# A change to a kernel

A Trainium2 kernel in raw Bass. Each change is traced through the code before it is run; then its result is given, and at the end why.

## The inputs

From the reference program:

~~~python
kernel_name = 'mk_macaron_d1_jaxref_r8_3c3bdf'
~~~

The reference program's inputs, by name, type and shape:

~~~text
L0_attn_x: float32 [1, 1024, 256]
L0_attn_Wq: float32 [256, 256]
L0_attn_bq: float32 [256]
L0_attn_Wk: float32 [256, 64]
L0_attn_bk: float32 [64]
L0_attn_Wv: float32 [256, 64]
L0_attn_bv: float32 [64]
L0_attn_Wo: float32 [256, 256]
L0_attn_bo: float32 [256]
L0_ffn_gate_w: float32 [16, 256]
L0_ffn_sgate_w: float32 [1, 256]
L0_ffn_w13: float32 [16, 352, 256]
L0_ffn_w2: float32 [16, 256, 176]
L0_ffn_shared_gate_up_w: float32 [1408, 256]
L0_ffn_shared_down_w: float32 [256, 704]
~~~

## The kernel

This version passes the check below. Parts that the changes do not touch are left out, as marked.

~~~python
import concourse.bass as bass
from concourse import mybir
from contextlib import ExitStack
F32, F16, BF16, I32 = mybir.dt.float32, mybir.dt.float16, mybir.dt.bfloat16, mybir.dt.int32
ALU, ACT, AX = mybir.AluOpType, mybir.ActivationFunctionType, mybir.AxisListType
P = 128
T, D = 1024, 256
TT = T // P
KC = D // P
NE, FE, FS = 16, 176, 704
TOPK = 4
FEXP = NE * FE
MX = FEXP // P
MT = -(-(FEXP + FS) // P)
FR = FEXP + FS - (MT - 1) * P
assert 2 * FR == P
NS = MT - MX
NX = T * 4 // P + NE - 1
FB = FE - P
WGU = 2 * KC * FE
WE_N = 2 * WGU + 4 * D
OFF_A, OFF_B = 2 * WGU, 2 * WGU + 2 * D
NST = 4
CAP = T + P
XR = D + NE + 2
NG_E = 4
WC = 3 * D
NG = NE + 1
# ... lines 29 to 34 stand in the diff
QKV = QW + 2 * KW
ROW = 32
GLO = P // ROW
GHI = NKV // GLO
EPS = 1e-5
WS = 64.0
NEG = -1.0e30
SCALE = HD ** -0.5
RING = 3
# ... lines 44 to 49 stand in the diff
    streams = [[], [], [], []]
    for t in range(-2, TT + 1):
        streams[1] += [("sp", t)] * (0 <= t < TT) + [("pj", t + 2)] * (t + 2 < TT) + [("kx", t - 1)] * (t >= 1)
    k, late = 0, []
    for i, t in enumerate(ORDER):
        streams[0].append(("q1", i))
        for h in range(NH):
# ... lines 57 to 69 left out
    for i, t in enumerate(ORDER):
        for g in range(GHI):
            for kt in range(t + 1):
                streams[3] += [("st", n, pair, 2 * i + g, g, kt, i) for pair in range(2)]
                if last:
                    streams[3].append(("pv",) + last)
                    if last[3] == ORDER[last[4]]:
# ... lines 77 to 82 left out
    def work(e):
        kind, t = e[0], e[1]
        if kind == "va":
            return [(DVE, 3.2)], []
        if kind == "pj":
            return [(PE, 1.0), (DVE, 1.2), (POOL, 1.8)], [("sp", t - 2)]
        if kind == "sp":
            return [(ACTE, 0.9), (DVE, 0.7)], [("pj", t)]
        if kind == "kx":
            return [(PE, 0.15), (ACTE, 1.1)], [("sp", t)]
        if kind == "q1":
            return [(PE, 0.5), (ACTE, 1.0)], [("kx", ORDER[t])]
        if kind == "m":
            cols = min(4, ORDER[e[2]] + 1 - 4 * e[4]) * P
# ... lines 97 to 101 left out
        if kind == "st":
            diag = e[5] == ORDER[e[6]]
# ... lines 104 to 115 left out
    free, done, ring, events, at = [0.0] * 4, {}, [0.0] * RING, [], [0] * 4
    def start(e):
        ops, after = work(e)
        begin = free[ops[0][0]]
        for a in after:
            if a[1] < 0:
                continue
            if a not in done:
                return None
            begin = max(begin, done[a])
# ... lines 126 to 128 left out
    while any(at[i] < len(streams[i]) for i in range(4)):
        ready = [(b, i) for i in range(4) if at[i] < len(streams[i])
                 for b in [start(streams[i][at[i]])] if b is not None]
        begin, i = min(ready)
        e = streams[i][at[i]]
        at[i] += 1
# ... lines 135 to 139 left out
        done[e if e[0] != "st" else e[:3]] = now
        if e[0] == "pv" and e[4] == ORDER[e[5]]:
            done[("last_pv", e[2])] = now
        if e[0] == "st" and e[2] == 1 and e[5] == ORDER[e[6]]:
            done[("last_st", e[3])] = now
# ... lines 145 to 148 left out
def staging_jobs():
    jobs = [("S", s) for s in range(NS)]
    for g, pairs in enumerate(((0, 2, 4), (6, 8, 10), (12, 14, 16), (18, 20))):
        jobs += [("P", m) for m in pairs] + [("A", g), ("B", g)]
    return jobs + [("Q", k) for k in range(KC)]
def expert_spans(m):
    f, out = m * P, []
    while f < (m + 1) * P:
        e, i = divmod(f, FE)
        n = min(FE - i, (m + 1) * P - f)
# ... lines 159 to 161 left out
def build(nc, x_in, w_in, gate_in, qkvo_in, bias_in, rope_in, ident_in, mask_in, out):
    ctx = ExitStack()
    with ctx:
        def sb(name, shape, dt):
            return ctx.enter_context(nc.sbuf_tensor(name, shape, dt))
        def sem(name):
            return ctx.enter_context(nc.semaphore(name))
# ... lines 169 to 171 left out
        acc_dram = [[nc.dram_tensor(f"acc_dram{f}{a}", (T + P, D), F32).ap() for a in range(2)] for f in range(2)]
        x_res = sb("x_res", [P, TT, D], F32)
        xT = sb("xT", [P, 2, KC, T], F16)
        W_sh = sb("W_sh", [P, 2, NS, WC], F16)
        W_ex = sb("W_ex", [P, NE, WE_N], F16)
# ... lines 177 to 211 left out
        qaug = R2[:, :].bitcast(F16).rearrange("p (t h r) -> p t h r", t=TT, r=ROW)
        acc = R2[:, :].rearrange("p (a t d) -> p a t d", a=2, t=TT)
        prob = R1[:, 0:4096].rearrange("p (s g n) -> p s g n", s=2, g=GLO)
        kT = sb("kT", [P, NKV, T], F16)
        stage = kT[:, :, :].rearrange("p g n -> p (g n)").bitcast(F32).rearrange("p (s n) -> p s n", s=NST)
# ... lines 217 to 228 left out
        zeros = rot_b[:, 0, 0:D]
# ... lines 230 to 240 left out
        o_hl = sb("o_hl", [P, 2, D], F16)
        oTT = sb("oTT", [P, 2, KC, P], F16)
        st = sb("st", [P, TT, 6], F32)
        mv = sb("mv", [P, TT, 2], F32)
        sd = sb("sd", [P, TT], F32)
        rs = sb("rs", [P, TT], F32)
# ... lines 247 to 252 stand in the diff
        top = sb("top", [P, TT, 8], F32)
        rest = sb("rest", [P, TT, NE + TOPK], F32)
        coef = sb("coef", [P, 4], F32)
        coef_of = sb("coef_of", [P, NE], F32)
        ones = sb("ones", [P, P], F16)
        below = sb("below", [P, P], F16)
# ... lines 259 to 264 left out
        s_w = [sem(f"s_w{i}") for i in range(NST)]
# ... lines 266 to 272 left out
        s_var = sem("s_var")
        s_sd = sem("s_sd")
# ... lines 275 to 289 left out
        s_zero = [sem(f"s_zero{f}") for f in range(2)]
# ... lines 291 to 305 left out
        s_sge = sem("s_sge")
        s_he = sem("s_he")
        s_hhie = sem("s_hhie")
        s_hloe = sem("s_hloe")
        s_hp = sem("s_hp")
        s_hTe = sem("s_hTe")
# ... lines 312 to 318 stand in the diff
        s_ready = sem("s_ready")
        s_xb = sem("s_xb")
        s_vals = sem("s_vals")
        s_swap = sem("s_swap")
        s_rot = sem("s_rot")
        s_qkhi = sem("s_qkhi")
# ... lines 325 to 327 left out
        s_m = sem("s_m")
# ... lines 329 to 336 left out
        jobs = staging_jobs()
# ... lines 338 to 343 left out
        def filled(eng, e):
            eng.wait_ge(s_fill[turn[e] % RING], turn[e] // RING + 1)
            return ring_bank[turn[e] % RING]
        def taken(eng, e):
            eng.wait_ge(s_free[turn[e] % RING], turn[e] // RING + 1)
        def free_of(e):
            return s_free[turn[e] % RING]
# ... lines 351 to 357 stand in the diff
            if kind == "S":
                return [(W_sh[:, part, i, :], src[:, 0:WC])]
            if kind == "Q":
                return [(qkvo_h[:, part, i, :], src[:, 0:QKV + D])]
            if kind == "P":
                out = []
                for half in range(2):
                    tile = src[:, half * 2 * D:(half + 1) * 2 * D].rearrange("p (u k n) -> p k u n", u=2, k=KC)
                    for e, f, c, n in expert_spans(i + half):
# ... lines 367 to 375 stand in the diff
            return range(first, first + counts[2 * s + c])
        job_of_tile = {1: 21, 3: 22, 5: 23, 7: 24, 13: 25, 15: 26}
        group_jobs = [max(j for j, job in enumerate(jobs) if job == ("B", g)) + 1 for g in range(NE // NG_E)]
        block = ctx.enter_context(nc.Block())
        w_rows = w_in.rearrange("m p n -> (m p) n")[:, 2 * D:3 * D]
        def load_job(eng, j):
            kind, i = jobs[j]
            to, done = stage[:, j % NST, :], s_w[j % NST]
            if kind == "S":
                eng.dma_start(to[:, 0:WC], w_in[MX + i]).then_inc(done, 16)
            elif kind == "Q":
                eng.dma_start(to[:, 0:QKV + D], qkvo_in[:, i, :]).then_inc(done, 16)
            elif kind == "P":
                eng.dma_start(to.rearrange("p (m n) -> p m n", m=2),
                              w_in[i:i + 2, :, 0:2 * D].rearrange("m p n -> p m n")).then_inc(done, 16)
            else:
                rows = w_rows[NG_E * i * FE:NG_E * (i + 1) * FE, :].rearrange("(e f) n -> f e n", e=NG_E)
                to = to.rearrange("p (e n) -> p e n", e=NG_E)
                if kind == "A":
# ... lines 395 to 401 stand in the diff
                n = f * NX + s
                if s == 0:
                    sp.wait_ge(s_tab, f + 1)
                    sp.wait_ge(s_pad, 16 * (NE * (f + 1) + 1))
                    sp.wait_ge(s_scat, 16 * NK * (f + 1))
                if n >= 8:
                    sp.wait_ge(s_xgp, n - 7)
                    sp.wait_ge(s_add[n % 2], adds_up_to(n - 8))
                r = sp.value_load(tab_r[0:1, s:s + 1], min_val=0, max_val=NE * CAP)
                sp.dma_start(row_f[:, n % 8, :], xg_dram[bass.ds(r, P), :]).then_inc(s_xg[n % 8], 16)
            def fill_pads(f):
                sp.wait_ge(s_pad_src, f + 1)
                if f == 0:
                    sp.dma_start(xg_dram[NE * CAP:NE * CAP + P, :], pad_f).then_inc(s_pad, 16)
                sp.wait_ge(s_tab_p, f + 1)
# ... lines 417 to 432 stand in the diff
                if t == TPC - 1:
                    sp.dma_start(ident[:], ident_in).then_inc(s_const, 16)
                    sp.dma_start(gate_f[:], gate_in).then_inc(s_const, 16)
                if t >= TT - 2:
                    load_job(sp, t - TT + 2)
            for j in range(2, NST):
                load_job(sp, j)
            sp.dma_start(maskf, mask_in).then_inc(s_late, 16)
# ... lines 441 to 462 stand in the diff
                nc.gpsimd.iota(e_row[:], pattern=[[CAP, NE]], base=1, channel_multiplier=0,
                               allow_small_or_imprecise_dtypes=True)
                nc.gpsimd.iota(step128[:], pattern=[[P, TT]], base=0, channel_multiplier=0,
                               allow_small_or_imprecise_dtypes=True)
                nc.gpsimd.iota(index[:], pattern=[[1, NX + 1]], base=0, channel_multiplier=0,
                               allow_small_or_imprecise_dtypes=True)
                nc.gpsimd.memset(ones[:], 1.0)
                nc.gpsimd.memset(zeros, 0.0).then_inc(s_pool, 1)
# ... lines 471 to 473 left out
            def attention_tiles(s):
                if s == 18:
                    pool.wait_ge(s_wlo, len(jobs))
                    nc.gpsimd.memset(kT[:, 0:NKV // 2, :].rearrange("p g n -> p (g n)").bitcast(F32), 0.0)
                elif s == 24:
                    nc.gpsimd.memset(kT[:, NKV // 2:NKV, :].rearrange("p g n -> p (g n)").bitcast(F32), 0.0)
# ... lines 480 to 485 stand in the diff
                    nc.gpsimd.memset(vals[:, :, :, HD:HD + 1], 1.0).then_inc(s_ready, 1)
            def pad_rows():
                nc.gpsimd.memset(pad_f[:, 0:D + NE], 0.0)
                nc.gpsimd.iota(pad_f[:, D + NE:XR].bitcast(I32), pattern=[[0, XR - D - NE]], base=T,
                               channel_multiplier=1).then_inc(s_pad_src, 1)
            def token_numbers():
                nc.gpsimd.iota(token, pattern=[[P, TT], [0, XR - D - NE]], base=0,
# ... lines 493 to 498 stand in the diff
            def scatter(f):
                pool.wait_ge(s_token, f + 1)
                pool.wait_ge(s_slot, f + 1)
                pool.wait_ge(s_xl[0], (2 * f + 1) * TPC)
                pool.wait_ge(s_xl[1], (2 * f + 1) * TPC)
                for t in range(TT):
                    for k in range(TOPK):
                        nc.gpsimd.indirect_dma_start(
                            xg_dram, bass.IndirectOffsetOnAxis(ap=slot[:, t, k:k + 1], axis=0),
                            row_f[:, t, :], None).then_inc(s_scat, 16)
            def add_up(f, s):
# ... lines 510 to 516 stand in the diff
                    acc_dram[f][n % 2], bass.IndirectOffsetOnAxis(ap=row_i[:, n % 8, D + NE:D + NE + 1], axis=0),
                    y_sb[:, n % 4, :], None, compute_op=ALU.add).then_inc(s_add[n % 2], 16)
            constants()
            token_numbers()
            pad_rows()
            low_parts(0)
            scatter(0)
# ... lines 524 to 531 stand in the diff
                if t >= 2:
                    pool.wait_ge(s_qklo, t - 1)
                cos = rope[:, 0, t, :].unsqueeze(1).to_broadcast([P, NH + NKV, HD])
                ra = rot_a[:, t % 2, :]
                nc.gpsimd.tensor_tensor(ra.rearrange("p (h d) -> p h d", d=HD),
                                        qkv[:, t % 2, 0:QW + KW].rearrange("p (h d) -> p h d", d=HD),
                                        cos, ALU.mult).then_inc(s_pool, 1)
                pool.wait_ge(s_pool, 3 + t)
                pool.wait_ge(s_swap, t + 1)
                nc.gpsimd.tensor_tensor(ra, ra, rot_b[:, t % 2], ALU.add).then_inc(s_rot, 1)
            pool.wait_ge(s_xn, 2 * TT)
            for t in range(TT):
                nc.gpsimd.tensor_tensor(x_res[:, t, :], x_res[:, t, :], bias[:, QKV:QKV + D],
                                        ALU.add).then_inc(s_xb, 1)
# ... lines 546 to 552 left out
        def _(act):
            def weights_high(j):
                act.wait_ge(s_w[j % NST], 16 * loads_up_to(j))
                parts = job_parts(j, 0)
                for to, src in parts:
                    ins = nc.scalar.activation(to, src, ACT.Copy, scale=WS)
                ins.then_inc(s_whi, 1)
                if j >= 1 and j + NST - 1 < len(jobs):
# ... lines 561 to 570 stand in the diff
                def evacuate(t):
# ... lines 572 to 590 stand in the diff
                if n >= 1:
                    act.wait_ge(s_v[c], n)
                nc.scalar.activation(sg[0:rows, c, :], bank[c][0:rows, :], ACT.Silu,
                                     scale=1.0 / WS).then_inc(s_sg[c], 1)
            def high(f, s, c):
                n, rows = f * NS + s, FR if s == NS - 1 else P
                act.wait_ge(s_v[c], n + 1)
                if n >= 2:
                    act.wait_ge(s_y[c], n - 1)
                nc.scalar.activation(hT[0:rows, 0, s % 2, c * CH:(c + 1) * CH], v[0:rows, s % 2, c, :],
# ... lines 601 to 607 left out
            def silu_expert(n):
                act.wait_ge(s_gue, n + 1)
                if n >= 2:
                    act.wait_ge(s_he, n - 1)
                nc.scalar.activation(sg_e[:, n % 2, :], gu_bank[n % 2][:, 0:FE], ACT.Silu,
                                     scale=1.0 / WS).then_inc(s_sge, 1)
            def high_expert(n):
                act.wait_ge(s_he, n + 1)
                if n >= 2:
                    act.wait_ge(s_hp, n - 1)
# ... lines 618 to 623 stand in the diff
                        silu(f, s, c)
                        if f == 0:
                            for j in jobs_of_position(s, c):
                                weights_high(j)
                        high(f, s, c)
                for s in range(-1, NX + 2):
                    n = f * NX + s
# ... lines 631 to 641 left out
            for e in events:
                kind, t = e[0], e[1]
                if kind == "sp":
                    act.wait_ge(s_rot, t + 1)
                    if t == 0:
                        act.wait_ge(s_ready, 2)
                    q = rot_a[:, t % 2, 0:QW].rearrange("p (h d) -> p h d", d=HD).unsqueeze(2)
                    k = rot_a[:, t % 2, QW:QW + KW].rearrange("p (h d) -> p h d", d=HD).unsqueeze(2)
                    nc.scalar.activation(qaug[:, t].rearrange("p h (a d) -> p h a d", d=HD)[:, :, 0:4:2, :],
                                         q.to_broadcast([P, NH, 2, HD]), ACT.Copy)
                    nc.scalar.activation(kaug[:, t].rearrange("p h (a d) -> p h a d", d=HD)[:, :, 0:2, :],
                                         k.to_broadcast([P, NKV, 2, HD]), ACT.Copy).then_inc(s_qkhi, 1)
                elif kind == "kx":
                    ps = filled(act, e)[:, 0:P].bitcast(F16).rearrange("p (a n) -> p a n", a=GHI)
                    for g in range(GLO):
                        rows = slice(ROW * g, ROW * (g + 1))
                        ins = nc.scalar.activation(kT[rows, g:NKV:GLO, t * P:(t + 1) * P], ps[rows], ACT.Copy)
                    ins.then_inc(free_of(e), 1)
                elif kind == "q1":
# ... lines 661 to 663 left out
                elif kind == "q2":
# ... lines 665 to 667 left out
                elif kind == "st":
                    n, pair = e[1], e[2]
                    act.wait_ge(s_st, 2 * n + pair + 1)
                    if n >= 2:
                        act.wait_ge(s_pv, n - 1)
                    nc.scalar.activation(prob[:, n % 2, 2 * pair:2 * pair + 2, :].rearrange("p g n -> p (g n)"),
                                         psum[:, 1024 * pair:1024 * (pair + 1)], ACT.Exp,
                                         scale=SCALE).then_inc(s_exp, 1)
                elif kind == "o":
# ... lines 677 to 681 left out
                elif kind == "f2a":
# ... lines 683 to 685 left out
                elif kind == "f2b":
# ... lines 687 to 689 left out
            layer_norm(2)
            ffn(1)
        @block.vector
        def _(dve):
            chain = [0]
            def link(ins):
                chain[0] += 1
# ... lines 697 to 709 stand in the diff
                    link(ins)
# ... lines 711 to 739 stand in the diff
                    if t > TPC:
                        low_part(t - 1)
                low_part(TT - 1)
            def router(f):
                dve.wait_ge(s_lg, f + 1)
                link(nc.vector.tensor_scalar(lg[:], bank[6][:, 0:TT * NG].rearrange("p (t e) -> p t e", t=TT),
                                             1.0 / WS, None, ALU.mult))
                link(nc.vector.tensor_reduce(mx[:], lg[:, :, 0:NE], axis=AX.X, op=ALU.max))
                nc.vector.tensor_tensor(lg[:, :, 0:NE], lg[:, :, 0:NE],
                                        mx[:, :].unsqueeze(2).to_broadcast([P, TT, NE]), ALU.subtract)
# ... lines 750 to 752 left out
                nc.vector.tensor_reduce(den[:, :, 0:1], ex[:, :, 0:NE], axis=AX.X, op=ALU.add)
                link(nc.vector.tensor_scalar(den[:, :, 1:2], ex[:, :, NE:NG], 1.0, None, ALU.add))
                link(nc.vector.reciprocal(rden[:], den[:]))
                link(nc.vector.tensor_tensor(pr[:, :, 0:NE], ex[:, :, 0:NE],
                                             rden[:, :, 0:1].to_broadcast([P, TT, NE]), ALU.mult))
                for t in range(TT):
                    ins = nc.vector.max(top[:, t, :], pr[:, t, :])
                link(ins)
                link(nc.vector.memset(top[:, :, TOPK:8], -1.0))
# ... lines 762 to 764 left out
                link(ins)
# ... lines 766 to 770 left out
                link(nc.vector.tensor_scalar(rden[:, :, 1], rden[:, :, 1], 0.5 / WS, None, ALU.mult))
            def chosen(keys, offset):
                at = rank[:, 0:TT * NE].rearrange("p (t e) -> p t e", t=TT)
                link(nc.vector.tensor_tensor(keys, at, offset.unsqueeze(1).to_broadcast([P, TT, NE]), ALU.add))
                link(nc.vector.scalar_tensor_tensor(out=keys, in0=rest[:, :, 0:NE], scalar=0.0, in1=keys,
                                                    op0=ALU.is_lt, op1=ALU.mult))
            def slots(f):
# ... lines 778 to 786 left out
                link(ins)
                nc.vector.tensor_scalar(slot[:], key8[:, :, 0:TOPK], -1.0, None, ALU.add).then_inc(s_slot, 1)
            def tables(f, piece):
                count, nx = rank[:, TT * NE:(TT + 1) * NE], NX + 1
                numbers = index[:].unsqueeze(2).to_broadcast([P, nx, NE])
                if piece == 1:
                    link(nc.vector.tensor_scalar(tab_f[:, 3, 0:NE], e_row[0:1], -1.0, None, ALU.add))
                    nc.vector.tensor_tensor(tab_p, tab_f[:, 3, 0:NE], count[0:1], ALU.add).then_inc(s_tab_p, 1)
                    link(nc.vector.tensor_tensor(over, count.unsqueeze(2).to_broadcast([P, NE, TT]),
                                                 step128[:].unsqueeze(1).to_broadcast([P, NE, TT]), ALU.is_gt))
                    link(nc.vector.tensor_reduce(tiles_e, over, axis=AX.X, op=ALU.add))
                    link(nc.vector.tensor_scalar(tiles_e, tiles_e, 1.0, None, ALU.max))
                    link(nc.vector.tensor_tensor_scan(ends, ones[:, 0:NE], tiles_e, 0.0, ALU.mult, ALU.add))
                    link(nc.vector.tensor_tensor(starts, ends, tiles_e, ALU.subtract))
                elif piece == 2:
                    nc.vector.tensor_tensor(past, numbers, ends.unsqueeze(1).to_broadcast([P, nx, NE]), ALU.is_ge)
                    link(nc.vector.tensor_tensor(begun, numbers, starts.unsqueeze(1).to_broadcast([P, nx, NE]),
                                                 ALU.is_ge))
                elif piece == 3:
                    link(nc.vector.tensor_tensor(whose, begun, past, ALU.subtract))
                    nc.vector.tensor_reduce(tab_f[:, 4, 0:nx], past[0:1], axis=AX.X, op=ALU.add)
                    link(nc.vector.tensor_tensor(begun[0:1], past[0:1],
                                                 tiles_e[0:1].unsqueeze(1).to_broadcast([1, nx, NE]), ALU.mult))
                else:
                    nc.vector.tensor_reduce(tab_f[:, 1, 0:nx], begun[0:1], axis=AX.X, op=ALU.add)
                    nc.vector.tensor_scalar(tab_e, tab_f[:, 4, 0:nx], NE - 1.0, None, ALU.min)
                    link(nc.vector.tensor_scalar(tab_f[:, 2, 0:nx], index[0:1], ends[0:1, NE - 1:NE], float(P),
                                                 ALU.is_lt, ALU.mult))
                    link(nc.vector.tensor_tensor(tab_f[:, 1, 0:nx], index[0:1], tab_f[:, 1, 0:nx], ALU.subtract))
                    link(nc.vector.tensor_tensor(tab_f[:, 1, 0:nx], tab_f[:, 1, 0:nx], tab_f[:, 2, 0:nx], ALU.mult))
                    nc.vector.scalar_tensor_tensor(out=tab_r, in0=tab_f[:, 4, 0:nx], scalar=float(CAP),
                                                   in1=tab_f[:, 1, 0:nx], op0=ALU.mult, op1=ALU.add).then_inc(s_tab, 1)
            def weights_low(j):
                dve.wait_ge(s_whi, j + 1)
                for (to, src), (hi, _) in zip(job_parts(j, 1), job_parts(j, 0)):
                    ins = nc.vector.scalar_tensor_tensor(out=to, in0=src, scalar=WS, in1=hi, op0=ALU.mult,
                                                         op1=ALU.subtract)
                ins.then_inc(s_wlo, 1)
            def gated(f, s, c):
                n, rows = f * NS + s, FR if s == NS - 1 else P
# ... lines 827 to 830 left out
                nc.vector.scalar_tensor_tensor(out=v[0:rows, s % 2, c, :], in0=up, scalar=1.0 / WS,
                                               in1=sg[0:rows, c, :], op0=ALU.mult, op1=ALU.mult).then_inc(s_v[c], 1)
            def low(f, s, c):
                n, rows = f * NS + s, FR if s == NS - 1 else P
                dve.wait_ge(s_hhi[c], n + 1)
                nc.vector.tensor_tensor(hT[0:rows, 1, s % 2, c * CH:(c + 1) * CH], v[0:rows, s % 2, c, :],
                                        hT[0:rows, 0, s % 2, c * CH:(c + 1) * CH],
                                        ALU.subtract).then_inc(s_hlo[c], 1)
            def shared_out(f, t):
                dve.wait_ge(s_y[t // TPC], (f + 1) * NS)
                nc.vector.scalar_tensor_tensor(out=x_res[:, t, :], in0=bank[4 + t // 2][:, (t % 2) * D:(t % 2 + 1) * D],
                                               scalar=rden[:, t, 1:2], in1=x_res[:, t, :], op0=ALU.mult,
                                               op1=ALU.add).then_inc(s_shared, 1)
            def gated_expert(n):
# ... lines 845 to 847 left out
                nc.vector.scalar_tensor_tensor(out=h_e[:, n % 2, :], in0=gu_bank[n % 2][:, FE:2 * FE], scalar=1.0 / WS,
# ... lines 849 to 854 left out
            def low_expert(n):
                dve.wait_ge(s_hhie, n + 1)
                nc.vector.tensor_tensor(h_hl[:, n % 2, 1, 0:FE], h_e[:, n % 2, :], h_hl[:, n % 2, 0, 0:FE],
# ... lines 858 to 862 left out
                                               in1=whose[:, s, :], op0=ALU.mult, op1=ALU.mult,
                                               accum_out=coef[:, n % 4:n % 4 + 1]).then_inc(s_coef, 1)
            def result_out(n):
                dve.wait_ge(s_ye, n + 1)
                dve.wait_ge(s_coef, n + 1)
                if n >= 4:
# ... lines 869 to 879 stand in the diff
                for s in range(NS):
                    for c in range(NC):
                        gated(f, s, c)
                        if (s, c) == (0, 0):
                            slots(f)
                        if f == 0:
# ... lines 886 to 898 left out
                link(nc.vector.memset(h_hl[:, :, :, FE:192], 0.0))
# ... lines 900 to 910 left out
                    if f == 0 and s in job_of_tile:
                        weights_low(job_of_tile[s])
            nc.vector.memset(pr[:, :, NE:NE + TOPK], -1.0)
            layer_norm(0)
            dve.wait_ge(s_ghi, 1)
            nc.vector.scalar_tensor_tensor(out=gate_h[:, 1], in0=gate_f[:], scalar=WS, in1=gate_h[:, 0],
# ... lines 917 to 923 stand in the diff
                if kind == "va":
                    for t in ORDER[:-2]:
                        taken(dve, ("f3", ORDER.index(t)))
                        ins = nc.vector.bn_stats(st[:, t, :], x_res[:, t, :])
                    link(ins)
                    for t in ORDER[:-2]:
                        nc.vector.bn_aggr(mv[:, t, :], st[:, t, :])
                elif kind == "pj":
# ... lines 932 to 934 left out
                    nc.vector.scalar_tensor_tensor(out=qkv[:, t % 2, :], in0=ps[:, 0:QKV], scalar=1.0 / WS,
                                                   in1=bias[:, 0:QKV], op0=ALU.mult,
                                                   op1=ALU.add).then_inc(free_of(e), 1)
                    taken(dve, e)
                    if t == 0:
                        dve.wait_ge(s_ready, 1)
# ... lines 941 to 944 left out
                    sin = rope[:, 1, t, :].rearrange("p (n e) -> p n e", e=2).unsqueeze(1)\
                        .to_broadcast([P, NH + NKV, HD // 2, 2])
                    nc.vector.tensor_tensor(rot_b[:, t % 2].rearrange("p (h n e) -> p h n e", n=HD // 2, e=2),
                                            x[:, :, :, ::-1], sin, ALU.mult).then_inc(s_swap, 1)
                elif kind == "sp":
# ... lines 950 to 952 left out
                    nc.vector.tensor_tensor(qaug[:, t, :, HD:2 * HD], q, qaug[:, t, :, 0:HD], ALU.subtract)
                    nc.vector.tensor_tensor(kaug[:, t, :, 2 * HD:3 * HD], k, kaug[:, t, :, 0:HD],
                                            ALU.subtract).then_inc(s_qklo, 1)
                elif kind == "m":
                    _, k, i, h, kc = e
                    t = ORDER[i]
# ... lines 959 to 961 left out
                    if (h % UH, kc) == (0, 0) and u >= 2:
                        dve.wait_ge(s_m, u - 1)
                    nc.vector.tensor_reduce(m_part[:, h, kc:kc + 1], ps[:, 0:n], axis=AX.X,
                                            op=ALU.max).then_inc(free_of(e), 1)
                elif kind == "mx":
                    u, t, h = t, ORDER[t // 2], slice(UH * (t % 2), UH * (t % 2 + 1))
                    taken(dve, last_m[u])
                    m_all = m_part[:, h, 0]
                    if t >= 4:
                        if u >= 1:
                            dve.wait_ge(s_m, u)
                        link(nc.vector.tensor_tensor(m_row[:], m_part[:, h, 0], m_part[:, h, 1], ALU.max))
                        m_all = m_row[:]
                    link(nc.vector.tensor_scalar(qaug[:, t, h, 24], m_all, -1.0, None, ALU.mult))
                    nc.vector.scalar_tensor_tensor(out=qaug[:, t, h, 25], in0=m_all, scalar=-1.0,
                                                   in1=qaug[:, t, h, 24], op0=ALU.mult,
                                                   op1=ALU.subtract).then_inc(s_m, 1)
                elif kind == "f1":
# ... lines 980 to 983 left out
                    link(nc.vector.reciprocal(o_rs[:, u % 2], ps[:, :, :, HD]))
# ... lines 985 to 987 left out
                    nc.vector.tensor_tensor(o, ps[:, :, :, 0:HD],
                                            o_rs[:, u % 2].unsqueeze(3).to_broadcast([P, GQ, GLO, HD]),
                                            ALU.mult).then_inc(free_of(e), 1)
                elif kind == "f2a":
                    dve.wait_ge(s_ohi, t + 1)
                    nc.vector.tensor_tensor(o_hl[:, 1], o_tok[:], o_hl[:, 0], ALU.subtract).then_inc(s_olo, 1)
                elif kind == "f3":
                    ps = filled(dve, e)
                    t = ORDER[t]
                    dve.wait_ge(s_xb, t + 1)
                    nc.vector.scalar_tensor_tensor(out=x_res[:, t, :], in0=ps[:, 0:D], scalar=1.0 / WS,
                                                   in1=x_res[:, t, :], op0=ALU.mult,
# ... lines 1000 to 1007 stand in the diff
                n = 0
                for k in range(k_parts):
                    for a, b in ((0, 0), (0, 1), (1, 0)):
                        ins = nc.tensor.matmul(o, stat(a, k), mov(b, k), start=first and n == 0,
                                               stop=last and n == 3 * k_parts - 1, **kw)
                        n += 1
                return ins
            def layer_norm(r, tiles=range(TT)):
                for t in tiles:
                    pe.wait_ge(s_xl[t // TPC], r * TPC + t % TPC + 1)
# ... lines 1018 to 1026 left out
            def gate_up(f, s, c):
# ... lines 1028 to 1032 left out
                for u in range(1 if s == NS - 1 else 2):
                    ins = split_product(
                        bank[2 * u + c][:, :],
                        lambda a, k: W_sh[:, a, s, (2 * u + k) * P:(2 * u + k + 1) * P],
                        lambda b, k: xT[:, b, k, c * CH:(c + 1) * CH], KC)
                ins.then_inc(s_gu[c], 1)
            def down(f, s, c):
                rows = FR if s == NS - 1 else P
                pe.wait_ge(s_hlo[c], f * NS + s + 1)
                for t in range(c * TPC, (c + 1) * TPC):
                    o = bank[4 + t // 2][:, (t % 2) * D:(t % 2 + 1) * D]
                    ins = split_product(o, lambda a, k: hT[0:rows, a, s % 2, t * P:(t + 1) * P],
                                        lambda b, k: W_sh[0:rows, b, s, 2 * D:3 * D], 1,
# ... lines 1046 to 1055 left out
            def expert_gate_up(f, s, e):
                n = f * NX + s
                if f == 0 and s < NE and s % NG_E == 0:
                    pe.wait_ge(s_wlo, group_jobs[s // NG_E])
# ... lines 1060 to 1062 left out
                ins = split_product(
                    gu_bank[n % 2][:, 0:2 * FE],
                    lambda a, k: xgT[:, n % 2, (a * KC + k) * P:(a * KC + k + 1) * P],
                    lambda b, k: W_ex[:, bass.ds(e, 1), b * WGU + k * 2 * FE:b * WGU + (k + 1) * 2 * FE]
# ... lines 1067 to 1079 left out
            def expert_down(f, s, e):
# ... lines 1081 to 1084 left out
                def rows(part, off, parts=P):
                    at = off + part * D
                    return W_ex[0:parts, bass.ds(e, 1), at:at + D].rearrange("p o n -> p (o n)")
                o, h = y_bank[n % 2][:, 0:D], hTe[:, n % 2, :]
                nc.tensor.matmul(o, h[:, 0:P], rows(0, OFF_A), start=True, stop=False)
                nc.tensor.matmul(o, h[:, 0:P], rows(1, OFF_A), start=False, stop=False)
                nc.tensor.matmul(o, h[:, P:2 * P], rows(0, OFF_A), start=False, stop=False)
                nc.tensor.matmul(o, h[0:64 + FB, 2 * P:3 * P], rows(0, OFF_B, 64 + FB), start=False, stop=False)
                nc.tensor.matmul(o, h[0:FB, 2 * P:3 * P], rows(1, OFF_B, FB), start=False,
                                 stop=True).then_inc(s_ye, 1)
            def ffn(f):
# ... lines 1096 to 1111 left out
                for t in range(TT):
                    later = TT - t
                    ins = nc.tensor.matmul(
                        bank[7][:, (t + 1) * NE:every].rearrange("p (t e) -> p t e", e=NE), ones[:],
                        sel[:, t, :].unsqueeze(1).to_broadcast([P, later, NE]),
# ... lines 1117 to 1128 left out
                for s in range(-1, NX + 2):
# ... lines 1130 to 1139 left out
                    if 1 <= s < NX + 1:
                        if s == 1:
                            pe.wait_ge(s_shared, f * TT + TPC)
# ... lines 1143 to 1146 left out
            def project(t, to):
                pe.wait_ge(s_xT, TT + t + 1)
                return split_product(to[:, 0:QKV], lambda a, k: xT[:, a, k, t * P:(t + 1) * P],
                                     lambda b, k: qkvo_h[:, b, k, 0:QKV], KC)
            layer_norm(1, range(TPC))
            pe.wait_ge(s_wlo, len(jobs))
            for t in range(2):
                project(t, ring_bank[t]).then_inc(s_fill[t], 1)
            layer_norm(1, range(TPC, TT))
            for e in events[2:]:
# ... lines 1157 to 1164 left out
                elif kind == "kx":
# ... lines 1166 to 1172 left out
                elif kind in ("q1", "q2"):
                    if kind == "q1":
                        t, groups = ORDER[t], range(GHI * GQ)
                        taken(pe, ("kx", t))
                    else:
                        pe.wait_ge(s_m, t + 1)
                        t, groups = ORDER[t // 2], range(GQ * (t % 2), GQ * (t % 2 + 1))
                    ps = out_bank.bitcast(F16)
                    for k, q in enumerate(groups):
                        ins = nc.tensor.transpose(ps[:, k * P:(k + 1) * P],
                                                  qaug[:, t, GLO * q:GLO * (q + 1), :].rearrange("p h r -> p (h r)"),
                                                  ident16[:])
                    ins.then_inc(full, 1)
                elif kind == "m":
                    _, k, i, h, kc = e
                    t = ORDER[i]
# ... lines 1189 to 1199 left out
                elif kind == "st":
                    _, n, pair, u, gh, kt, i = e
                    t = ORDER[i]
                    if n >= 1:
                        pe.wait_ge(s_exp, 2 * (n - 1) + pair + 1)
                    if kt == 0 and pair == 0:
                        taken(pe, ("q2", u))
                    for gl in (2 * pair, 2 * pair + 1):
                        ins = nc.tensor.matmul(bank[gl], kT[:, gh * GLO + gl, kt * P:(kt + 1) * P],
                                               qT2[:, u % 4, :, :], start=True, stop=kt != t)
                        if kt == t:
                            ins = nc.tensor.matmul(bank[gl].rearrange("p (j n) -> p j n", j=GQ), identb[:],
                                                   maskb[:, 1, :].unsqueeze(1).to_broadcast([P, GQ, P]),
                                                   start=False, stop=True)
                    ins.then_inc(s_st, 1)
                elif kind == "pv":
                    _, n, u, gh, kt, i = e
                    t = ORDER[i]
# ... lines 1218 to 1226 left out
                elif kind == "f1":
# ... lines 1228 to 1233 left out
                elif kind == "f2b":
# ... lines 1235 to 1242 left out
                elif kind == "f3":
# ... lines 1244 to 1260 left out
def program_and_arrays(np, bacc, x, Wq, bq, Wk, bk, Wv, bv, Wo, bo, gate_w, sgate_w, w13, w2, sgu, sdn):
# ... lines 1262 to 1264 left out
    def lhs(rows):
        full = np.zeros((MT * P, D), f32)
        full[:len(rows)] = rows
        return full.reshape(MT, P, KC, P).transpose(0, 3, 2, 1).reshape(MT, P, D)
    gate_rows = np.concatenate([w13[:, :FE].reshape(FEXP, D), sgu[:FS]])
    up_rows = np.concatenate([w13[:, FE:].reshape(FEXP, D), sgu[FS:]])
    down = np.zeros((MT * P, D), f32)
# ... lines 1272 to 1285 left out
    after = np.triu(np.full((P, P), NEG, f32), 1)
# ... lines 1287 to 1295 left out
~~~

## The check

Each version is built for the chip and then run in the instruction-level simulator with its race detector on. The run must end, and the outputs must be finite and agree with the reference within bounds. A version can fail by a data race, a semaphore race, a deadlock, NaN or inf, wrong values, a read of memory that it has not written, or a refusal by the build. The simulator fills memory that was never written with NaN and refuses most reads of bytes that still belong to an earlier tile. The race detector takes semaphore waits and drains, with what follows from them, as order. Queue order serves between TensorE's matmuls and transposes, except in the row-tile case below; on another engine it does not order a compute instruction's write after an earlier compute instruction's read, whatever the distance. It also counts as data races, when nothing orders them, two engines on one PSUM bank and 32-partition quadrant, reads included; two matmuls from different row tiles of one tiling mode into one bank and quadrant; and two Pool instructions in which different Q7 cores both read or both write the same 16 partitions, the cores being counted from each operand's start partition. A wait on an engine's compute instruction covers its earlier compute instructions. Most reads of SBUF or PSUM bytes last written under another tensor's name are refused, padding included.

## Change 1, to the kernel above

~~~diff
--- before.py
+++ after.py
@@ -29,6 +29,7 @@
 NC = 2
 CH = T // NC
 TPC = TT // NC
+NP = TT // 2
 NH, NKV, HD = 32, 8, 8
 GQ = NH // NKV
 QW, KW = NH * HD, NKV * HD
@@ -44,6 +45,8 @@
 ORDER = (2, 3, 7, 6, 5, 4, 1, 0)
 UH = NH // GHI
 AHEAD = 1
+LN_TILES = (TPC, 2, TT)
+LN_BASE = (0, 2, 6)
 RINGED = ("pj", "kx", "q1", "m", "q2", "f1", "f2b", "f3")
 def attention_schedule():
     PE, DVE, ACTE, POOL = range(4)
@@ -247,6 +250,7 @@
         lg = sb("lg", [P, TT, NG], F32)
         mx = sb("mx", [P, TT], F32)
         ex = sb("ex", [P, TT, NG], F32)
+        zeros2 = ex[:, :, :].rearrange("p t n -> p (t n)")[:, 0:P]
         den = sb("den", [P, TT, 2], F32)
         rden = sb("rden", [P, TT, 2], F32)
         pr = sb("pr", [P, TT, NE + TOPK], F32)
@@ -312,7 +316,8 @@
         s_ye = sem("s_ye")
         s_ysb = sem("s_ysb")
         s_add = [sem(f"s_add{i}") for i in range(2)]
-        s_acc = [sem(f"s_acc{h}") for h in range(2)]
+        s_acc = [sem(f"s_acc{g}") for g in range(NP)]
+        s_zero_src = sem("s_zero_src")
         s_comb = sem("s_comb")
         s_ident = sem("s_ident")
         s_out = sem("s_out")
@@ -351,7 +356,7 @@
         def adds_up_to(n):
             return 16 * (n // 2 + 1)
         def loads_up_to(j):
-            return sum(2 if jobs[i][0] == "B" else 1 for i in range(j % NST, j + 1, NST))
+            return j // NST + 1
         def job_parts(j, part):
             kind, i = jobs[j]
             src = stage[:, j % NST, :]
@@ -367,9 +372,10 @@
                         to = W_ex[:, e, part * WGU:(part + 1) * WGU].rearrange("p (k u f) -> p k u f", k=KC, u=2)
                         out += [(to[:, k, :, f:f + n], tile[:, k, :, c:c + n]) for k in range(KC)]
                 return out
-            rows, off = (P, OFF_A) if kind == "A" else (64 + FB, OFF_B)
-            return [(W_ex[0:rows, NG_E * i:NG_E * (i + 1), off + part * D:off + (part + 1) * D],
-                     src[0:rows].rearrange("p (e n) -> p e n", e=NG_E))]
+            off = OFF_A if kind == "A" else OFF_B
+            at = [(0, P)] if kind == "A" else [(0, 64)] if part else [(0, 64), (64, FB)]
+            return [(W_ex[r:r + rows, NG_E * i:NG_E * (i + 1), off + part * D:off + (part + 1) * D],
+                     src[0:rows].rearrange("p (e n) -> p e n", e=NG_E)) for r, rows in at]
         def jobs_of_position(s, c):
             counts = (1, 1, 1, 2, 2, 2, 2, 2, 2, 2, 2, 1)
             first = 1 + sum(counts[:2 * s + c])
@@ -395,7 +401,6 @@
                     eng.dma_start(to, rows[0:P]).then_inc(done, 16)
                 else:
                     eng.dma_start(to[0:FB], rows[P:FE]).then_inc(done, 16)
-                    eng.dma_start(to[64:64 + FB], rows[P:FE]).then_inc(done, 16)
         @block.sync
         def _(sp):
             def load_tokens(f, s):
@@ -417,16 +422,21 @@
                 for e in range(NE):
                     r = sp.value_load(tab_p[0:1, e:e + 1], min_val=0, max_val=NE * CAP - P)
                     sp.dma_start(xg_dram[bass.ds(r, P), :], pad_f).then_inc(s_pad, 16)
-            def clear(f, a):
-                sp.dma_start(acc_dram[f][a].rearrange("(t p) d -> p t d", p=P),
-                             zeros.unsqueeze(1).to_broadcast([P, TT + 1, D])).then_inc(s_zero[f], 16)
+            def clear_first(a):
+                sp.dma_start(acc_dram[0][a].rearrange("(t p) d -> p t d", p=P),
+                             zeros.unsqueeze(1).to_broadcast([P, TT + 1, D])).then_inc(s_zero[0], 16)
+            def clear_second(i):
+                a, half = i // 2, slice(i % 2 * P, (i % 2 + 1) * P)
+                sp.wait_ge(s_m, 2 * i + 1)
+                sp.dma_start(acc_dram[1][a][:, half].rearrange("(t p) d -> p t d", p=P),
+                             zeros2.unsqueeze(1).to_broadcast([P, TT + 1, P])).then_inc(s_zero[1], 16)
             def load_sums(f):
                 for n in (f * NX + NX - 2, f * NX + NX - 1):
                     sp.wait_ge(s_add[n % 2], adds_up_to(n))
-                for h in range(2):
+                for g in range(NP):
                     for a in range(2):
-                        rows = acc_dram[f][a][h * CH:(h + 1) * CH, :].rearrange("(t p) d -> p t d", p=P)
-                        sp.dma_start(acc[:, a, h * TPC:(h + 1) * TPC, :], rows).then_inc(s_acc[h], 16)
+                        rows = acc_dram[f][a][g * 2 * P:(g + 1) * 2 * P, :].rearrange("(t p) d -> p t d", p=P)
+                        sp.dma_start(acc[:, a, 2 * g:2 * g + 2, :], rows).then_inc(s_acc[g], 16)
             xv = x_in.rearrange("(t p) d -> t p d", p=P)
             for t in range(TT):
                 sp.dma_start(x_res[:, t, :], xv[t]).then_inc(s_x[t], 16)
@@ -441,22 +451,23 @@
             sp.dma_start(bias[:], bias_in).then_inc(s_late, 16)
             sp.dma_start(rope[:], rope_in).then_inc(s_late, 16)
             fill_pads(0)
-            for a in range(2):
-                clear(0, a)
             ov = out.rearrange("(t p) d -> p t d", p=P)
             for f in range(2):
                 if f:
+                    sp.wait_ge(s_zero_src, 1)
+                    for i in range(4):
+                        clear_second(i)
                     fill_pads(f)
                 for s in range(NX):
                     load_tokens(f, s)
-                    if f == 0 and s in (26, 32):
-                        clear(1, s // 32)
+                    if f == 0 and s in (3, 4):
+                        clear_first(s - 3)
                 load_sums(f)
-            for h in range(2):
-                half = slice(h * TPC, (h + 1) * TPC)
-                sp.wait_ge(s_comb, 2 + h + 1)
-                sp.dma_start(ov[:, half, :], x_res[:, half, :]).then_inc(s_out, 16)
-            sp.wait_ge(s_out, 32)
+            for g in range(NP):
+                pair = slice(2 * g, 2 * g + 2)
+                sp.wait_ge(s_comb, NP + g + 1)
+                sp.dma_start(ov[:, pair, :], x_res[:, pair, :]).then_inc(s_out, 16)
+            sp.wait_ge(s_out, 16 * NP)
         @block.gpsimd
         def _(pool):
             def constants():
@@ -480,6 +491,8 @@
                 elif s == 28:
                     nc.gpsimd.memset(kaug[:], 0.0)
                     nc.gpsimd.memset(vals[:], 0.0).then_inc(s_pool, 1)
+                elif s == 30:
+                    nc.gpsimd.memset(zeros2, 0.0).then_inc(s_zero_src, 1)
                 elif s == 32:
                     pool.wait_ge(s_pool, 2)
                     nc.gpsimd.memset(kaug[:, :, :, 24:26], 1.0)
@@ -493,6 +506,9 @@
                                channel_multiplier=1).then_inc(s_token, 1)
             def low_parts(r):
                 for t in range(TPC):
+                    if r == 1 and t == 2:
+                        pool.wait_ge(s_comb, NP)
+                        nc.gpsimd.memset(qaug[:, :, :, 24:32], 0.0).then_inc(s_ready, 1)
                     pool.wait_ge(s_xh, r * TT + t + 1)
                     nc.gpsimd.tensor_tensor(x_hl[:, t, 1, :], xn[:, t, :], x_hl[:, t, 0, :],
                                             ALU.subtract).then_inc(s_xl[0], 1)
@@ -510,7 +526,7 @@
                 n = f * NX + s
                 pool.wait_ge(s_ysb, n + 1)
                 if s == 0:
-                    pool.wait_ge(s_zero[f], 32)
+                    pool.wait_ge(s_zero[f], 64 if f else 32)
                 if n >= 2:
                     pool.wait_ge(s_add[n % 2], adds_up_to(n - 2))
                 nc.gpsimd.indirect_dma_start(
@@ -524,8 +540,6 @@
             for s in range(NX):
                 add_up(0, s)
                 attention_tiles(s)
-            pool.wait_ge(s_comb, 2)
-            nc.gpsimd.memset(qaug[:, :, :, 24:32], 0.0).then_inc(s_ready, 1)
             low_parts(1)
             for t in range(TT):
                 taken(pool, ("pj", t))
@@ -561,10 +575,10 @@
                     act.wait_ge(s_wlo, j)
                     load_job(act, j + NST - 1)
             def layer_norm(r):
-                def deviation(h, tiles=TPC):
-                    act.wait_ge(s_var, 2 * r + h + 1)
-                    half = slice(h * TPC, h * TPC + tiles)
-                    nc.scalar.activation(sd[:, half], mv[:, half, 1], ACT.Sqrt).then_inc(s_sd, 1)
+                def deviation(g):
+                    act.wait_ge(s_var, LN_BASE[r] + g + 1)
+                    part = slice(g * LN_TILES[r], (g + 1) * LN_TILES[r])
+                    nc.scalar.activation(sd[:, part], mv[:, part, 1], ACT.Sqrt).then_inc(s_sd, 1)
                 def high_part(t):
                     act.wait_ge(s_xn, r * TT + t + 1)
                     nc.scalar.activation(x_hl[:, t, 0, :], xn[:, t, :], ACT.Copy).then_inc(s_xh, 1)
@@ -572,19 +586,23 @@
                     act.wait_ge(s_xps, r * TT + t + 1)
                     ps = bank[t % 4][:, 0:256].bitcast(F16).rearrange("p (a k n) -> p a k n", a=2, k=KC)
                     nc.scalar.activation(xT[:, :, :, t * P:(t + 1) * P], ps, ACT.Copy).then_inc(s_xT, 1)
-                deviation(0, TT if r == 2 else TPC)
+                deviation(0)
                 for t in range(TPC):
                     high_part(t)
+                    if r == 1 and t % 2:
+                        deviation(t // 2 + 1)
                 if r == 0:
                     act.wait_ge(s_const, N_CONST)
                     nc.scalar.activation(gate_h[:, 0], gate_f[:], ACT.Copy, scale=WS).then_inc(s_ghi, 1)
                     weights_high(0)
-                if r < 2:
+                if r == 0:
                     deviation(1)
                 for t in range(TT):
                     evacuate(t)
                     if t + TPC < TT:
                         high_part(t + TPC)
+                    if r == 1 and t == 0:
+                        deviation(NP - 1)
             def silu(f, s, c):
                 n, rows = f * NS + s, FR if s == NS - 1 else P
                 act.wait_ge(s_gu[c], n + 1)
@@ -618,6 +636,8 @@
                 nc.scalar.activation(h_hl[:, n % 2, 0, 0:FE], h_e[:, n % 2, :], ACT.Copy).then_inc(s_hhie, 1)
             def ffn(f):
                 act.wait_ge(s_d, f + 1)
+                if f:
+                    act.wait_ge(s_zero[1], 64)
                 nc.scalar.activation(ex[:], lg[:], ACT.Exp).then_inc(s_ex, 1)
                 for s in range(NS):
                     for c in range(NC):
@@ -697,13 +717,14 @@
                 ins.then_inc(s_dve, 1)
                 dve.wait_ge(s_dve, chain[0])
             def layer_norm(r):
-                def statistics(h):
-                    tiles = range(h * TPC, (h + 1) * TPC) if r < 2 else ORDER[-2:]
+                size = LN_TILES[r]
+                def statistics(g):
+                    tiles = range(g * size, (g + 1) * size) if r < 2 else ORDER[-2:]
                     for t in tiles:
                         if r == 0:
                             dve.wait_ge(s_x[t], 16)
                         elif r == 1:
-                            dve.wait_ge(s_comb, h + 1)
+                            dve.wait_ge(s_comb, g + 1)
                         else:
                             taken(dve, ("f3", ORDER.index(t)))
                         ins = nc.vector.bn_stats(st[:, t, :], x_res[:, t, :])
@@ -711,29 +732,41 @@
                     for t in tiles:
                         ins = nc.vector.bn_aggr(mv[:, t, :], st[:, t, :])
                     link(ins)
-                    var = mv[:, h * TPC:(h + 1) * TPC, 1] if r < 2 else mv[:, :, 1]
+                    var = mv[:, g * size:(g + 1) * size, 1]
                     nc.vector.tensor_scalar(var, var, EPS, None, ALU.add).then_inc(s_var, 1)
                 def normalise(t):
-                    if t == 0 or (t == TPC and r < 2):
-                        h = t // TPC
-                        dve.wait_ge(s_sd, 2 * r + h + 1)
-                        half = slice(t, t + TPC if r < 2 else TT)
-                        link(nc.vector.reciprocal(rs[:, half], sd[:, half]))
+                    if t % size == 0:
+                        g = t // size
+                        dve.wait_ge(s_sd, LN_BASE[r] + g + 1)
+                        part = slice(t, t + size)
+                        link(nc.vector.reciprocal(rs[:, part], sd[:, part]))
                     nc.vector.tensor_scalar(xn[:, t, :], x_res[:, t, :], mv[:, t, 0:1], rs[:, t:t + 1],
                                             ALU.subtract, ALU.mult).then_inc(s_xn, 1)
                 def low_part(t):
                     dve.wait_ge(s_xh, r * TT + t + 1)
                     nc.vector.tensor_tensor(x_hl[:, t, 1, :], xn[:, t, :], x_hl[:, t, 0, :],
                                             ALU.subtract).then_inc(s_xl[1], 1)
+                if r == 1:
+                    for g in range(NP):
+                        combine(0, g)
+                        statistics(g)
+                        if g:
+                            normalise(2 * g - 2)
+                            normalise(2 * g - 1)
+                    normalise(TT - 2)
+                    for t in range(TPC, TT - 1):
+                        low_part(t)
+                        if t == TPC:
+                            normalise(TT - 1)
+                    low_part(TT - 1)
+                    return
                 statistics(0)
                 if r == 0:
                     dve.wait_ge(s_const, N_CONST)
                     nc.vector.tensor_copy(ident16[:], ident[:]).then_inc(s_ident, 1)
                 for t in range(TPC):
                     normalise(t)
-                if r == 1:
-                    combine(0, 1)
-                if r < 2:
+                if r == 0:
                     statistics(1)
                 for t in range(TPC, TT):
                     normalise(t)
@@ -869,11 +902,11 @@
                     dve.wait_ge(s_add[n % 2], adds_up_to(n - 4))
                 nc.vector.tensor_scalar(y_sb[:, n % 4, :], y_bank[n % 2][:, 0:D], coef[:, n % 4:n % 4 + 1], None,
                                         ALU.mult).then_inc(s_ysb, 1)
-            def combine(f, h):
-                half = slice(h * TPC, (h + 1) * TPC)
-                dve.wait_ge(s_acc[h], 32 * (f + 1))
-                link(nc.vector.tensor_tensor(x_res[:, half, :], x_res[:, half, :], acc[:, 0, half, :], ALU.add))
-                nc.vector.tensor_tensor(x_res[:, half, :], x_res[:, half, :], acc[:, 1, half, :],
+            def combine(f, g):
+                pair = slice(2 * g, 2 * g + 2)
+                dve.wait_ge(s_acc[g], 32 * (f + 1))
+                link(nc.vector.tensor_tensor(x_res[:, pair, :], x_res[:, pair, :], acc[:, 0, pair, :], ALU.add))
+                nc.vector.tensor_tensor(x_res[:, pair, :], x_res[:, pair, :], acc[:, 1, pair, :],
                                         ALU.add).then_inc(s_comb, 1)
             def ffn(f):
                 router(f)
@@ -917,7 +950,6 @@
                                            op0=ALU.mult, op1=ALU.subtract).then_inc(s_glo, 1)
             weights_low(0)
             ffn(0)
-            combine(0, 0)
             layer_norm(1)
             for e in events:
                 kind, t = e[0], e[1]
@@ -1000,8 +1032,8 @@
                                                    op1=ALU.add).then_inc(free_of(e), 1)
             layer_norm(2)
             ffn(1)
-            combine(1, 0)
-            combine(1, 1)
+            for g in range(NP):
+                combine(1, g)
         @block.tensor
         def _(pe):
             def split_product(o, stat, mov, k_parts, first=True, last=True, **kw):
~~~

### Trace

1. Hunks in order.
- Constants: NP=4, LN_TILES=(4,2,8), LN_BASE=(0,2,6).
- `zeros2`: view of `ex`, 128 of 8*17=136 columns.
- Semaphores: `s_acc` goes from 2 to 4; `s_zero_src` is new.
- `loads_up_to` and `job_parts` for B jobs; the second B DMA is removed.
- SP: `clear` is split into `clear_first` and `clear_second`; sums are loaded by pairs; output is stored by pairs.
- Pool: `zeros2` memset at s=30; the `qaug[..24:32]` memset moves into `low_parts(1)`; `s_zero` count 64 for f=1.
- ACT: deviations by pair in r=1; `s_zero[1]` wait before `ex`.
- DVE: r=1 norm interleaved with `combine`; pair `combine`; tail loops.

2. Staging counts. NS=28-22=6, so the jobs are S 0-5, P 6-8, A 9, B 10, P 11-13, A 14, B 15, P 16-18, A 19, B 20, P 21-22, A 23, B 24, Q 25-26. Each job now issues one DMA with +16, so slot j%4 has j//4+1 completions at job j. Job 10 is the third on slot 2, and 10//4+1=3. Job 24 gives 7 on slot 0 (0,4,...,24). The counts agree.

3. B parts. FB=48. Part 0 writes W_ex rows 0:64 from stage rows 0:64, and rows 64:112 from stage rows 0:48. The DMA fills only rows 0:48. Are rows 48:64 of the slot written? Job 10 follows P job 6 on slot 2, which filled all 128 rows and 1024 columns. Job 15 follows 11 (P), job 20 follows 16 (P), and job 24 follows 20, whose rows 48:64 remain from 16. They are finite and under the same tensor. They meet zeros from `h_hl[:, :, :, FE:192]`, 16 columns, which are rows 48:64. Closed.

4. Rows 64:112 of part 1 are no longer written. Does anyone read them? `rows(1, OFF_B, FB)` reads 0:48, and `rows(0, OFF_B, 64 + FB)` reads part 0 rows 0:112, whose upper rows hold the same high weights as before. `weights_low` zips a one-entry list with a two-entry list. It pairs rows 0:64 low with rows 0:64 high, both from `src[0:64]`. The ACT copy from partition 0 to partition 64 covers 48 rows, starts on quadrant boundaries and stays inside the 128 partitions. Slot reuse: ACT waits `s_wlo >= j`, DVE had waited `s_whi`, and the increment sits on the last of the two ACT copies. Closed.

5. `clear_first`. The source `zeros` is a memset in `constants()`; `fill_pads(0)` has already made SP wait `s_pad_src` 1, which is a later Pool instruction. Can waiting until s=3,4 deadlock with `add_up(0,0)`, which needs `s_zero[0]` 32? SP's trips 0..4 have n<8, so they wait only on `s_tab`, `s_pad` and `s_scat`, none of which follows an add. The clears issue before trip 8 first waits on adds. The later DVE overwrite of `rot_b` follows `s_acc`, hence the adds, hence Pool's wait of 32. Closed.

6. `zeros2`. Pool at s=30 writes `ex` after `add_up(0,30)` waited `s_ysb` 31. The DVE instruction behind that count follows `router(0)` and its `ex` reads, and a wait covers earlier instructions. ACT's exp preceded those reads. SP waits `s_zero_src` 1 before reading. The next `ex` writer, ACT in `ffn(1)`, waits `s_zero[1]` 64. Four clears (a,half)=(0,0),(0,1),(1,0),(1,1) cover 1152 rows by 256 columns of both accumulators and give exactly 64. Pool's first add of f=1 waits the same 64. Any use of `ex` in omitted lines cannot be checked.

7. `clear_second` waits `s_m` at 1,3,5,7. `mx` raises it once per unit, 16 units. Does attention need SP work queued behind this? Its sums were loaded in `load_sums(0)` before; `fill_pads(1)` serves only the second ffn. No cycle.

8. `load_sums`: g=0 loads rows 0:256 into tiles 0:2, and g=3 loads rows 768:1024 into 6:8. Two DMAs per g give 32 per f, and `combine` waits 32*(f+1). All follow the two `s_add` waits, which name full counts. The output loop waits `s_comb` 5..8 and DVE makes 4+4 increments. `s_out` ends at 64. Closed.

9. Norm counts. `s_var` and `s_sd`: r=0 raises each by 2, r=1 by 4, r=2 by 1, so the bases 0, 2, 6 fit. `normalise` takes reciprocals at t=0,4 for r=0, at even t for r=1, and at t=0 for r=2, with slices of 4, 2 and 8.

10. r=1 interlock by hand. DVE: combine0, stats0 (`s_var` 3), combine1, stats1 (4), then normalise(0) waits `s_sd` 3. ACT's deviation(0) needed only `s_var` 3. ACT high(0), high(1), deviation(1) gives `s_sd` 4. DVE combine2, stats2, normalise(2) waits 4, then normalise(3). ACT high(2), high(3), deviation(2) gives 5, with `s_var` 5 present. DVE combine3, stats3, normalise(4) waits 5, then normalise(5), then normalise(6) waits `s_sd` 6.

11. That 6 is deviation(3), after `evacuate(0)` and high(4). Evacuate(0) needs the PE transpose of tile 0, which needs Pool's low part 0. Pool does t=0 and 1 before its `s_comb` 4 wait, and high(4) needs normalise(4), already done. So 6 arrives. At t=2 Pool waits `s_comb` 4, raised by combine3, which depends on no Pool low part. No cycle there.

12. DVE then runs low(4), normalise(7), low(5), low(6), low(7). low(5) needs high(5), after evacuate(1), fed by Pool tile 1. high(7) follows evacuate(3) and needs normalise(7), which waits only for high(4) via low(4). PE's project(0) and project(1) need evacuations 0 and 1. Everything progresses.

13. The `qaug` memset aliases `acc` in R2. Do all `acc` reads finish first? `s_comb` 4 is on the last addition of combine3 and covers the earlier ones. ACT's first `sp` needs `s_ready` 2. The vals increment and this one are both Pool instructions in order, so DVE's wait for 1 keeps its meaning.

14. Same-engine hazards. `combine` links its first addition. `statistics` waits `s_comb` g+1 before reading the second, which also covers `normalise` reads of `x_res`. `bn_stats`, `bn_aggr` and reciprocal are linked before use. Rewrites of `mv`, `rs` and `sd` hit tiles last read in r=0, with many links or `s_var` waits between. r=2's `sd` write follows `s_var` 7. Final `combine(1,g)` pairs are disjoint. Closed.

15. Weighing. No fault survives. The riskiest access is the Pool memset of `qaug` over `acc` while the norm is under way, closed by `pool.wait_ge(s_comb, NP)`; next is `ex` lent as a zero source, closed by `act.wait_ge(s_zero[1], 64)`. What remains is omitted aliases and waits. The forecast is a pass.

Verdict before the run: it passes the check (chance of passing: 87 in 100).

### Result

The version passed the check. It also gave the right result on a Trainium2 chip.

## Why change 1 passed

A near version read memory that it had not written, or went out of bounds:

~~~text
RuntimeError: Attempt to read data for sbuf tensor W_ex (id: 9) accessed memory that's partially uninitialized
~~~

From that version to this one:

~~~diff
--- before.py
+++ after.py
@@ -373,8 +373,8 @@
                         out += [(to[:, k, :, f:f + n], tile[:, k, :, c:c + n]) for k in range(KC)]
                 return out
-            rows, off = (P, OFF_A) if kind == "A" else (FB, OFF_B)
-            at = [0] if kind == "A" or part else [0, 64]
+            off = OFF_A if kind == "A" else OFF_B
+            at = [(0, P)] if kind == "A" else [(0, 64)] if part else [(0, 64), (64, FB)]
             return [(W_ex[r:r + rows, NG_E * i:NG_E * (i + 1), off + part * D:off + (part + 1) * D],
-                     src[0:rows].rearrange("p (e n) -> p e n", e=NG_E)) for r in at]
+                     src[0:rows].rearrange("p (e n) -> p e n", e=NG_E)) for r, rows in at]
         def jobs_of_position(s, c):
             counts = (1, 1, 1, 2, 2, 2, 2, 2, 2, 2, 2, 1)
~~~

The riskiest place is the 16-row gap between FB = 48 and row 64 of the B block. `expert_down` reads it in `rows(0, OFF_B, 64 + FB)`, which is W_ex rows 0:112, while only h rows 48:64 are zero (`h_hl[:, :, :, FE:192]`, columns 176 to 191). A zero factor does not excuse unwritten weights: the check refuses the read, and a NaN there would survive the product.

The near version used `(FB, OFF_B)` with `at = [0, 64]`, so its high part wrote rows 0:48 and 64:112 and left 48:64 unwritten. That fits its message, "sbuf tensor W_ex ... partially uninitialized". The reading matmul is not named but is likely this one. Here `[(0, 64), (64, FB)]` writes all 112 rows.

Rows 48:64 are copied from `stage`, although `eng.dma_start(to[0:FB], rows[P:FE])` fills only 48 rows. They are written and finite because earlier P jobs filled all 128 rows of the same slots: 6 before 10, 11 before 15, 16 before 20 and 24. The old kernel covered the gap by copying `64 + FB` rows in one piece. The rule on unwritten reads comes from the check and the message; the coverage comes from the code.

The trace in hindsight. The forecast was right. Steps 3 and 4 decided it. Step 3 asked who writes stage rows 48:64 and traced each B job to a P job in its slot; step 4 compared the written rows with those each matmul reads. Recounted, the job numbers, 48 and 112 rows, four clears for 64, bases 0, 2, 6 and four `s_acc` semaphores all hold. Step 6 left other uses of `ex` in omitted lines open; the pass settles that for the simulator, and the correct chip result is consistent with it. Step 3 did not state that leaving the gap unwritten would be refused, which the near run shows.

To carry over. When a copy into padded weight rows is split or shortened, compare the union of written rows with the full row range each matmul reads, gap rows included, even where the other operand is zero; then check that the copy's source rows were themselves written earlier.
